# A change to a kernel

A Trainium2 kernel in raw Bass. Each change is traced through the code before it is run; then its result is given, and at the end why.

## The inputs

From the reference program:

~~~python
kernel_name = 'mk_seq_preln_d1_jaxref_r4_da95c1'
_drawn_inputs = setup_inputs
def setup_inputs(seed: int=0):
    np.random.seed(seed)
    _w = jnp.asarray
    def _L0_attn_setup():
        import jax, jax.numpy as jnp
        import numpy as np
        B, S, D = (4, 512, 256)
        key = jax.random.key(seed)
        k1, k2, k3, k4 = jax.random.split(key, 4)
        x = jax.random.normal(k1, (B, S, D), dtype=jnp.float32)
        Qw = jax.random.normal(k2, (D, D), dtype=jnp.float32) / 40
        Kw = jax.random.normal(k3, (D, D), dtype=jnp.float32) / 40
        Vw = jax.random.normal(k4, (D, D), dtype=jnp.float32) / 40
        return {'x': x, 'Qw': Qw, 'Kw': Kw, 'Vw': Vw}
    _L0_attn_in = _L0_attn_setup()
    def _L0_ffn_setup():
        import jax, jax.numpy as jnp
        import numpy as np
        D_IN, D_H, D_OUT = (256, 256, 256)
        D_MOE = 1024
        N_EXPERTS = 8
        TOP_K = 2
        key = jax.random.key(seed)
        ks = jax.random.split(key, 10)
        s = lambda d: 1.0 / np.sqrt(d)
        x = jax.random.normal(ks[0], (2, 512, D_IN), dtype=jnp.float32)
        W_in = jax.random.normal(ks[1], (D_IN, D_H), dtype=jnp.float32) * s(D_IN)
        b_in = jnp.zeros((D_H,), jnp.float32)
        W_gate = jax.random.normal(ks[2], (D_H, N_EXPERTS), dtype=jnp.float32) * s(D_H)
        b_gate = jnp.zeros((N_EXPERTS,), jnp.float32)
        W1 = jax.random.normal(ks[3], (N_EXPERTS, D_H, D_MOE), dtype=jnp.float32) * s(D_H)
        b1 = jnp.zeros((N_EXPERTS, D_MOE), jnp.float32)
        W2 = jax.random.normal(ks[4], (N_EXPERTS, D_MOE, D_H), dtype=jnp.float32) * s(D_MOE)
        b2 = jnp.zeros((N_EXPERTS, D_H), jnp.float32)
        W_out = jax.random.normal(ks[5], (D_H, D_OUT), dtype=jnp.float32) * s(D_H)
        b_out = jnp.zeros((D_OUT,), jnp.float32)
        return {'x': x, 'W_in': W_in, 'b_in': b_in, 'W_gate': W_gate, 'b_gate': b_gate, 'W1': W1, 'b1': b1, 'W2': W2, 'b2': b2, 'W_out': W_out, 'b_out': b_out}
    _L0_ffn_in = _L0_ffn_setup()
    _d = {'L0_attn_x': _L0_attn_in['x'], 'L0_attn_Qw': _L0_attn_in['Qw'], 'L0_attn_Kw': _L0_attn_in['Kw'], 'L0_attn_Vw': _L0_attn_in['Vw'], 'L0_ffn_W_in': _L0_ffn_in['W_in'], 'L0_ffn_b_in': _L0_ffn_in['b_in'], 'L0_ffn_W_gate': _L0_ffn_in['W_gate'], 'L0_ffn_b_gate': _L0_ffn_in['b_gate'], 'L0_ffn_W1': _L0_ffn_in['W1'], 'L0_ffn_b1': _L0_ffn_in['b1'], 'L0_ffn_W2': _L0_ffn_in['W2'], 'L0_ffn_b2': _L0_ffn_in['b2'], 'L0_ffn_W_out': _L0_ffn_in['W_out'], 'L0_ffn_b_out': _L0_ffn_in['b_out']}
    _x0 = _d['L0_attn_x']
    _d['L0_attn_x'] = jax.random.normal(jax.random.fold_in(jax.random.key(seed), 1), (1, 4096, 256), dtype=_x0.dtype)
    del _x0
    return _d
def setup_inputs(seed=0):
    import zlib
    import numpy as np
    out = dict(_drawn_inputs(seed))
    spreads = {'L0_ffn_b_in': (0.0, 0.1),
     'L0_ffn_b_gate': (0.0, 0.1),
     'L0_ffn_b1': (0.0, 0.1),
     'L0_ffn_b2': (0.0, 0.1),
     'L0_ffn_b_out': (0.0, 0.1)}
    factors = {}
    for name, (base, spread) in spreads.items():
        noise = np.random.default_rng([zlib.crc32(name.encode()), seed]).standard_normal(out[name].shape)
        drawn = base * np.exp(spread * noise) if base else spread * noise
        out[name] = jnp.asarray(drawn.astype(out[name].dtype))
    for name, factor in factors.items():
        out[name] = (out[name] * factor).astype(out[name].dtype)
    return out
~~~

## The kernel

This version passes the check below. Parts that the changes do not touch are left out, as marked.

~~~python
from contextlib import ExitStack
import concourse.bass as bass
from concourse import mybir
F32 = mybir.dt.float32
F32R = mybir.dt.float32r
BF16 = mybir.dt.bfloat16
I32 = mybir.dt.int32
U32 = mybir.dt.uint32
ALU = mybir.AluOpType
ACT = mybir.ActivationFunctionType
AX = mybir.AxisListType
P = 128
# ... lines 13 to 19 left out
    pe.matmul(out, w[0], m[1], start=False, stop=False)
    return pe.matmul(out, w[1], m[0], start=False, stop=stop)
# ... lines 22 to 29 stand in the diff
        [lambda h: ("ln2", h, 2)],
        [lambda h: ("fT", h)],
# ... lines 32 to 36 left out
    def ffn_group():
# ... lines 38 to 42 left out
                last_fT = out[0][1]
        if loads < NH and 2 * loads + 1 < fins and loads - 1 <= last_fT:
# ... lines 45 to 50 stand in the diff
        scores = [("qk", s, c) for c in range(nc_of(s))] if s < NT else []
        exps = []
        if 1 <= s <= NT:
            plan.append(("mx", s - 1))
            exps = [("ex", s - 1, c) for c in range(nc_of(s - 1))]
            plan += exps[:2]
            exps = exps[2:]
        if scores:
            plan.append(scores.pop(0))
        if last_pv:
            plan.append(last_pv)
            last_pv = None
        plan += [("fin", i) for i in finished]
# ... lines 64 to 66 left out
        if k < NH:
            ahead = [("xT", k)] if s % 2 == 0 else [("qm", k), ("v", k)]
        if k + 1 < NH:
            if s % 2 == 0:
                ahead = ahead + [("ln1", k + 1, 0)]
            else:
                ahead = [("ln1", k + 1, 1), ahead[0], ("ln1", k + 1, 2), ahead[1]]
# ... lines 74 to 78 left out
        for n, (j, c) in enumerate(slots):
            if scores:
                plan.append(scores.pop(0))
            plan.append(("tp", j, c))
            if exps:
                plan.append(exps.pop(0))
            if last_pv:
                plan.append(last_pv)
            last_pv = ("pv", j, c)
            upto = (n + 1) * len(ahead) // len(slots)
            plan += ahead[placed:upto] + ffn_group()
            placed = upto
# ... lines 91 to 96 stand in the diff
    S, D = x_in.shape[1], x_in.shape[2]
    E, F = W1.shape[0], W1.shape[2]
    K2 = 2
    NT = S // P
    NH = NT // 2
    DC = D // P
    CH = 4 * P
    NCH = S // CH
    HC = F // P
    TS = 2 * P
    REGION = S + TS
    NTILES = (K2 * S + E * (TS - 1)) // TS
    ROW = D + 1
    NOWHERE = 1.0e6
    SCALE = 1.0 / float(D) ** 0.5
    NS = 10
    GW = D + E
    assert D == 256 and E == 8 and F == 1024 and S % CH == 0
    x = x_in.rearrange("a s d -> (a s) d")
    y_out = out.rearrange("a s d -> (a s) d")
    xs = nc.dram_tensor("routed_rows", [E * REGION + TS, ROW], F32).ap()
    yk = nc.dram_tensor("expert_rows", [K2 * S, D], F32).ap()
    x2d = nc.dram_tensor("x_after_attention", [S, D], F32).ap()
    plan = make_plan(NT)
# ... lines 121 to 123 left out
    KINDS = ("wT", "M", "G", "xT", "qm", "v", "fT", "t", "pre")
    HILO = ("M", "xT", "qm", "v", "fT")
    job, hijob = {}, {}
    for it in plan:
        if it[0] in KINDS:
# ... lines 129 to 134 left out
    with ExitStack() as keep:
        def sbk(name, shape, dt):
            return keep.enter_context(nc.sbuf_tensor(name, shape, dt))
        def sem(name):
            return keep.enter_context(nc.semaphore(name))
        ident = sbk("ident", [P, P], F32)
        route_w = sbk("route_w", [P, NT, K2], F32)
        tile_row = sbk("tile_row", [1, NTILES], I32)
        tile_expert = sbk("tile_expert", [1, NTILES], I32)
        pad_row = sbk("pad_row", [1, E], I32)
        scores = sbk("scores", [P, NS, CH], F32)
        assert DC * F == HC * D == 4 * CH and NS >= 10
        w1r0 = scores[:, NS - 8:NS - 4, :].rearrange("p s n -> p (s n)").rearrange("p (c n) -> p c n", c=DC)
# ... lines 148 to 153 stand in the diff
            ps_s = [ctx.enter_context(nc.psum_tensor(f"ps_s{k}", [P, CH], F32)) for k in range(2)]
            ps_t = [ctx.enter_context(nc.psum_tensor(f"ps_t{k}", [P, CH], F32)) for k in range(2)]
            ps_o = [ctx.enter_context(nc.psum_tensor(f"ps_o{k}", [P, CH], F32)) for k in range(2)]
            ps_m = [ctx.enter_context(nc.psum_tensor(f"ps_m{k}", [P, CH], F32)) for k in range(2)]
            xT = [sb(f"xT{k}", [P, DC, S], F32R) for k in "hl"]
# ... lines 159 to 166 left out
            trow = sb("trow", [P, 2, K2, ROW], F32)
            Mw = [sb(f"Mw{k}", [P, DC, D], F32R) for k in "hl"]
            Vws = [sb(f"Vw{k}", [P, DC, D], F32R) for k in "hl"]
            Wi = [sb(f"Wi{k}", [P, DC, GW], F32R) for k in "hl"]
            pad = sb("pad", [P, ROW], F32)
            causal = sb("causal", [P, CH], F32)
            bin_row = sb("bin_row", [P, D], F32)
            bin_col = sb("bin_col", [P, DC], F32)
# ... lines 175 to 177 left out
            before = sb("before", [P, P], BF16)
            ones = sb("ones", [P, P], BF16)
            earlier = sb("earlier", [P, E, E], F32)
            target_i = sb("target_i", [P, NT, K2], I32)
            target = sb("target", [P, NT, K2], F32)
# ... lines 183 to 196 left out
            pick = [sb(f"pick{k}", [P, 2, E], F32) for k in range(K2)]
            prod = sb("prod", [P, K2, 2, E], F32)
            lk = sb("lk", [P, K2, 2], F32)
# ... lines 200 to 206 left out
            posf = sb("posf", [P, 2, K2], F32)
            slot = sb("slot", [P, NT, K2], U32)
            tabe = sb("tabe", [1, 4, E], F32)
            tabj = sb("tabj", [1, E, E], F32)
# ... lines 211 to 224 stand in the diff
            vchain = sem("vchain")
            pchain = sem("pchain")
            var_ready = [sem(f"var_ready{k}") for k in (1, 2)]
            log_done = [sem(f"log_done{k}") for k in (1, 2)]
            rstd_guess = [sem(f"rstd_guess{k}") for k in (1, 2)]
            ln_done = sem("ln_done")
# ... lines 231 to 236 stand in the diff
            scores_full = sem("scores_full")
            scores_out = sem("scores_out")
# ... lines 239 to 252 left out
            scattered = sem("scattered")
            tables = sem("tables")
# ... lines 255 to 261 stand in the diff
                    sp.dma_start(xn[h % 2][:], x[h * 2 * P:(h + 1) * 2 * P, :].rearrange(
# ... lines 263 to 269 stand in the diff
                for c in range(DC):
                    sp.dma_start(bin_col[:, c:c + 1],
                                 b_in[c * P:(c + 1) * P].rearrange("(p a) -> p a", a=1)).then_inc(w_in, 16)
                for h in range(1, 2):
                    load_x(h)
                for it in plan:
                    if it[0] == "xT" and it[1] + 2 < NH:
# ... lines 277 to 287 left out
                    elif it[0] == "ld2" and it[1] < NH - 1:
# ... lines 289 to 293 left out
                        sp.dma_start(xn2[:], x2d[h * 2 * P:(h + 1) * 2 * P, :].rearrange(
                            "(t p) d -> p t d", p=P)).then_inc(x2_ld, 16)
# ... lines 296 to 309 stand in the diff
            @block.gpsimd
            def _(pool):
# ... lines 312 to 316 left out
                link(pool.memset(ident[:], 0.0))
                pool.affine_select(out=ident[:], in_=ident[:], compare_op=ALU.not_equal, fill=1.0, base=0,
                                   pattern=[[-1, P]], channel_multiplier=1).then_inc(consts, 1)
                link(pool.memset(causal[:], 0.0))
                pool.affine_select(out=causal[:, CH - P:], in_=causal[:, CH - P:], compare_op=ALU.is_ge, fill=NEG,
                                   base=0, pattern=[[-1, P]], channel_multiplier=1).then_inc(consts, 1)
                link(pool.memset(before[:], 0.0))
                pool.affine_select(out=before[:], in_=before[:], compare_op=ALU.is_ge, fill=1.0, base=0,
                                   pattern=[[-1, P]], channel_multiplier=1).then_inc(consts, 1)
                pool.memset(ones[:], 1.0).then_inc(consts, 1)
                link(pool.memset(earlier[:], 0.0))
                pool.affine_select(out=earlier[:], in_=earlier[:], compare_op=ALU.is_ge, fill=1.0, base=0,
                                   pattern=[[-1, E], [1, E]], channel_multiplier=0).then_inc(consts, 1)
                pool.iota(target_i[:], pattern=[[2 * P, NT], [1, K2]], base=0,
                          channel_multiplier=2).then_inc(consts, 1)
                pool.iota(base_i[:], pattern=[[REGION, E]], base=0, channel_multiplier=0).then_inc(consts, 1)
                pool.iota(tau_i[:], pattern=[[1, NTILES]], base=0, channel_multiplier=0).then_inc(consts, 1)
                link(pool.memset(pad[:], 0.0))
                pool.memset(pad[:, D:ROW], NOWHERE).then_inc(consts, 1)
                for it in plan:
                    if it[0] == "route" and it[2] == 0:
# ... lines 338 to 341 left out
                        pool.wait_ge(wdone, 1)
                        pool.tensor_copy(trow[:, :, :, D], target[:, 2 * h:2 * h + 2, :]).then_inc(t_ready, 1)
                    elif it[0] == "place" and it[2] == 1:
# ... lines 345 to 347 left out
                        for s in range(2):
                            for k in range(K2):
                                pool.indirect_dma_start(
                                    xs, bass.IndirectOffsetOnAxis(ap=slot[:, 2 * h + s, k:k + 1], axis=0),
                                    trow[:, s, k, :], None, bounds_check=E * REGION - 1).then_inc(scattered, 16)
                pool.wait_ge(scattered, 16 * 2 * K2 * NH)
# ... lines 354 to 362 stand in the diff
                    src = ps_m[job[it] % 2][:, 0:w]
                    if len(dst.shape) == 3:
# ... lines 365 to 371 stand in the diff
                    elif it[0] == "qm":
                        hi(it, QT[it[1] % 2][0][:])
# ... lines 374 to 377 left out
                    elif it[0] == "ex":
                        _, i, c = it
# ... lines 380 to 382 left out
                        p = scores[:, g % NS, 0:w]
                        nc.scalar.activation(p, p, ACT.Exp, bias=negm[:, i:i + 1], scale=SCALE,
                                             accum_out=lsum[:, i, c:c + 1]).then_inc(exp_done, 1)
                    elif it[0] == "tp":
                        _, i, c = it
# ... lines 388 to 392 left out
                        nc.scalar.copy(PT[g % 2][0][:, 0:w], ps_t[g % 2][:, 0:w]).then_inc(pt_hi, 1)
                    elif it[0] in ("ln1", "ln2") and it[2] == 1:
# ... lines 395 to 398 left out
                        nc.scalar.activation(nw[k][:, 2, :], nw[k][:, 1, :], ACT.Exp,
                                             scale=-0.5).then_inc(rstd_guess[k], 1)
# ... lines 401 to 406 stand in the diff
                    n = job[it]
# ... lines 408 to 418 stand in the diff
                                at = ce * D + cd * P
                                last = pe.transpose(ps[:, at:at + P], wraw[it[1]][:, cd, ce * P:(ce + 1) * P],
                                                    ident[:])
                        last.then_inc(misc_full, 1)
                    elif kind == "M":
                        pe.wait_ge(misc_done, job[("wT", 1)] + 1)
                        ps = bank(it)
                        for cd in range(DC):
                            for ce in range(DC):
                                last = pe.matmul(ps[:, cd * D:(cd + 1) * D], wTr[0][:, ce, cd * P:(cd + 1) * P],
                                                 wTr[1][:, ce, :], start=(ce == 0), stop=(ce == DC - 1))
                        last.then_inc(misc_full, 1)
# ... lines 431 to 437 stand in the diff
                                last = pe.matmul(ps[:, cd * E:(cd + 1) * E], w, wg[:, ce, :],
                                                 start=(ce == 0), stop=(ce == DC - 1))
                        last.then_inc(misc_full, 1)
                    elif kind in ("xT", "fT"):
                        h = it[1]
                        if kind == "xT":
# ... lines 444 to 446 left out
                        src = xn[h % 2] if kind == "xT" else xn2
                        ps = bank(it)
                        for s in range(2):
                            for c in range(DC):
                                at = c * 2 * P + s * P
                                last = pe.transpose(ps[:, at:at + P], src[:, s, c * P:(c + 1) * P], ident[:])
                        last.then_inc(misc_full, 1)
                    elif kind == "qm":
                        h = it[1]
                        pe.wait_ge(misc_done, max(job[("xT", h)], job[("M", 0)]) + 1)
                        ps = bank(it)
                        for c2 in range(DC):
                            for c1 in range(DC):
                                last = mm3(pe, ps[:, c2 * D:(c2 + 1) * D],
                                           [m[:, c1, c2 * P:(c2 + 1) * P] for m in Mw],
                                           [t[:, c1, h * 2 * P:(h + 1) * 2 * P] for t in xT],
                                           c1 == 0, c1 == DC - 1)
# ... lines 464 to 470 stand in the diff
                                at = (2 * h + s) * P
                                last = mm3(pe, ps[:, s * D:(s + 1) * D], [t[:, c, at:at + P] for t in xT],
                                           [w[:, c, :] for w in Vws], c == 0, c == DC - 1)
                        last.then_inc(misc_full, 1)
# ... lines 475 to 481 stand in the diff
                                       [w[:, c, :] for w in Wi], c == 0, c == DC - 1)
                        last.then_inc(misc_full, 1)
                    elif kind == "pre":
                        h = it[1]
                        pe.wait_ge(sel_ready, h + 1)
                        ps = bank(it)
# ... lines 488 to 490 left out
                    elif kind == "qk":
                        _, i, c = it
                        g = chunk0[i] + c
                        w, wide = width(i, c)
                        if c == 0:
                            pe.wait_ge(misc_done, job[("qm", i // 2)] + 1)
# ... lines 497 to 499 left out
                        for d in range(DC):
                            last = mm3(pe, ps_s[g % 2][:, 0:wide], [q[:, d, at:at + P] for q in QT[i // 2 % 2]],
                                       [t[:, d, c * CH:c * CH + wide] for t in xT], d == 0, d == DC - 1)
                        last.then_inc(scores_full, 1)
                    elif kind == "tp":
                        _, i, c = it
# ... lines 506 to 510 left out
                        for k in range(w // P):
                            last = pe.transpose(ps_t[g % 2][:, k * P:(k + 1) * P],
                                                scores[:, g % NS, k * P:(k + 1) * P], ident[:])
                        last.then_inc(pt_full, 1)
                    elif kind == "pv":
                        _, i, c = it
# ... lines 517 to 529 left out
            def _(dve):
# ... lines 531 to 535 left out
                def layernorm(k, h, src, dst, ready, piece):
# ... lines 537 to 545 left out
                    elif piece == 2:
# ... lines 547 to 550 left out
                        for s in range(2):
                            last = dve.tensor_scalar(dst[:, s, :], src[s], mv[k][:, s, 0:1], y[:, s:s + 1],
                                                     ALU.subtract, ALU.mult)
                        last.then_inc(ready, 1)
                def lo(it, dst, hi_part):
                    dve.wait_ge(misc_hi, hijob[it] + 1)
                    src = ps_m[job[it] % 2][:, 0:dst.free_size()].rearrange("p (c n) -> p c n", c=dst.shape[1])
# ... lines 558 to 581 stand in the diff
                    elif kind == "M":
                        lo(it, Mw[1][:], Mw[0][:])
                    elif kind == "G":
# ... lines 585 to 587 left out
                        link(dve.tensor_copy(Wi[0][:, :, D:GW], g2))
                        dve.tensor_tensor(Wi[1][:, :, D:GW], g2, f32(Wi[0][:, :, D:GW]),
                                          ALU.subtract).then_inc(wdone, 1)
# ... lines 591 to 593 left out
                    elif kind == "ln1":
# ... lines 595 to 597 left out
                    elif kind == "ln2":
                        h = it[1]
                        if h < NH - 1:
# ... lines 601 to 608 left out
                    elif kind == "xT":
                        at = slice(it[1] * 2 * P, (it[1] + 1) * 2 * P)
                        lo(it, xT[1][:, :, at], xT[0][:, :, at])
                    elif kind == "qm":
# ... lines 613 to 619 left out
                    elif kind == "qk":
                        _, i, c = it
# ... lines 622 to 624 left out
                        if g >= NS:
                            dve.wait_ge(pt_full, g - NS + 1)
# ... lines 627 to 636 left out
                    elif kind == "tp":
                        _, i, c = it
# ... lines 639 to 641 left out
                        dve.tensor_tensor(PT[g % 2][1][:, 0:w], ps_t[g % 2][:, 0:w],
                                          f32(PT[g % 2][0][:, 0:w]), ALU.subtract).then_inc(pt_lo, 1)
# ... lines 644 to 653 left out
                    elif kind == "t":
                        _, h, s = it
                        if s == 0 and h >= 1:
                            dve.wait_ge(scattered, 16 * 2 * K2 * h)
# ... lines 658 to 671 left out
                    elif kind == "route" and it[2] == 1:
                        link(dve.tensor_reduce(rank[:], cmp[:, 0], AX.X, ALU.add))
                        dve.tensor_scalar(sel[:], rank[:], float(K2), None, ALU.is_lt).then_inc(sel_ready, 1)
# ... lines 675 to 677 left out
                    elif kind == "route":
# ... lines 679 to 682 left out
                        dve.tensor_tensor(gd[:], lk[:, 1, :], lk[:, 0, :], ALU.subtract).then_inc(gate_diff, 1)
                    elif kind == "pre":
# ... lines 685 to 691 left out
                        if it[1] == NH - 1:
                            dve.tensor_copy(pad_row[:], cnt[0:1, :]).then_inc(counted, 1)
# ... lines 694 to 731 left out
                dve.tensor_scalar(tile_row[:], part, float(E * REGION), None, ALU.min).then_inc(tables, 1)
# ... lines 733 to 741 left out
        with ExitStack() as ctx:
            def sb(name, shape, dt):
                return ctx.enter_context(nc.sbuf_tensor(name, shape, dt))
# ... lines 745 to 747 left out
            ps_e = [[ctx.enter_context(nc.psum_tensor(f"ps_e{p}{s}", [P, CH], F32)) for s in range(2)]
# ... lines 749 to 792 left out
            def _(sp):
                def load(t, p, head):
                    r = sp.snap(sp.value_load(tile_row[0:1, bass.ds(t, 1)], min_val=0, max_val=E * REGION))
                    e = sp.snap(sp.value_load(tile_expert[0:1, bass.ds(t, 1)], min_val=0, max_val=E - 1))
                    if not head:
                        done = sp.snap(t - 1)
                        q1 = sp.snap(DC * (t - 1))
                        q2 = sp.snap(HQ * (t - 1))
                        sp.wait_ge(xt_full, done)
                        sp.wait_ge(idx_done, done)
                    sp.dma_start(xr[p][:], xs[bass.ds(r, TS), :].rearrange("(a q) d -> q a d", q=P))\
                      .then_inc(in_x[p], 16)
                    if not head:
                        sp.wait_ge(w1_lo, q1)
                    sp.dma_start(w1r[p], W1[bass.ds(e, 1), :, :].rearrange("a (c q) n -> q (a c) n", q=P))\
                      .then_inc(in_w1[p], 16)
                    if not head:
                        sp.wait_ge(w2_lo, q2)
                    sp.dma_start(w2r[p], W2[bass.ds(e, 1), :, :].rearrange("a (q c) n -> q (a c) n", c=HC))\
                      .then_inc(in_w2[p], 16)
                    if not head:
                        sp.wait_ge(e_out, done)
                    sp.dma_start(b1s[p][:], b1[bass.ds(e, 1), :].rearrange("a (q c) -> q (a c)", c=HC))\
                      .then_inc(in_b[p], 16)
                    sp.dma_start(b2s[p][:], b2[bass.ds(e, 1), :].partition_broadcast(P).rearrange(
                        "q a n -> q (a n)")).then_inc(in_b[p], 16)
                sp.dma_start(xr[0][:], xs[0:TS, :].rearrange("(a q) d -> q a d", q=P)).then_inc(in_x[0], 16)
# ... lines 820 to 829 left out
            def _(pool):
                def store(t, p, head):
# ... lines 832 to 837 left out
                    for s in range(2):
                        pool.indirect_dma_start(
                            yk, bass.IndirectOffsetOnAxis(ap=eidx[p][:, s:s + 1], axis=0), esb[p][:, s, :], None,
                            bounds_check=K2 * S - 1, oob_is_err=False).then_inc(e_stored[p], 16)
# ... lines 842 to 846 left out
            def _(act):
# ... lines 848 to 852 left out
                def split_w2(t, p, q):
                    if q == 0:
                        act.wait_ge(in_w2[p], 16 * (half(t) + 1))
                    nc.scalar.copy(w2[p][0][:, 2 * q:2 * q + 2, :], w2r[p][:, 2 * q:2 * q + 2, :]).then_inc(w2_hi, 1)
                def rows_hi(t):
                    act.wait_ge(xt_full, t + 1)
                    nc.scalar.copy(xrT[0][:], ps_x[:].rearrange("q (c n) -> q c n", c=DC)).then_inc(xt_hi, 1)
# ... lines 860 to 887 left out
                nc.scalar.copy(wo[0][:], wor[:]).then_inc(wo_hi, 1)
            @block.tensor
            def _(pe):
                def rows(t, p, head):
# ... lines 892 to 894 left out
                    for s in range(2):
                        for c in range(DC):
                            at = c * TS + s * P
                            last = pe.transpose(ps_x[:, at:at + P], xr[p][:, s, c * P:(c + 1) * P], ident[:])
                    last.then_inc(xt_full, 1)
                def tile(t, p, first, head, last_tile):
                    for q in range(HQ):
# ... lines 902 to 908 left out
                        for k in range(2):
                            h = 2 * q + k
                            for c in range(DC):
                                last = mm3(pe, ps_h[q % 2][:, k * TS:(k + 1) * TS], [w[:, c, h, :] for w in w1[p]],
# ... lines 913 to 916 left out
                    for q in range(HQ):
# ... lines 918 to 922 left out
                        for h in (2 * q, 2 * q + 1):
                            for s in range(2):
# ... lines 925 to 930 stand in the diff
                n = (NTILES - 3) // 2
                with pe.Fori(0, n) as j:
# ... lines 933 to 937 left out
            def _(dve):
                def split_w1(t, p, c):
                    dve.wait_ge(w1_hi, DC * t + (c + 1))
                    dve.tensor_tensor(w1[p][1][:, c].rearrange("q h m -> q m h"),
                                      w1r[p][:, c, :].rearrange("q (m h) -> q m h", h=HC),
                                      f32(w1[p][0][:, c]).rearrange("q h m -> q m h"),
                                      ALU.subtract).then_inc(w1_lo, 1)
                def split_w2(t, p, q):
                    dve.wait_ge(w2_hi, HQ * t + (q + 1))
                    at = slice(2 * q, 2 * q + 2)
                    dve.tensor_tensor(w2[p][1][:, at, :], w2r[p][:, at, :], f32(w2[p][0][:, at, :]),
                                      ALU.subtract).then_inc(w2_lo, 1)
                def rows_lo(t):
                    dve.wait_ge(xt_hi, t + 1)
                    dve.tensor_tensor(xrT[1][:], ps_x[:].rearrange("q (c n) -> q c n", c=DC), f32(xrT[0][:]),
                                      ALU.subtract).then_inc(xt_lo, 1)
                def tile(t, p, head, last):
                    for q in range(HQ):
# ... lines 956 to 959 left out
                        dve.tensor_tensor(midT[1][:, at, :], mid[:, at, :], f32(midT[0][:, at, :]),
                                          ALU.subtract).then_inc(mid_lo, 1)
# ... lines 962 to 986 left out
        with ExitStack() as ctx:
            def sb(name, shape, dt):
                return ctx.enter_context(nc.sbuf_tensor(name, shape, dt))
            NB, NR = 6, 3
            ps_c = [ctx.enter_context(nc.psum_tensor(f"ps_c{k}", [P, CH], F32)) for k in range(NR)]
            ps_y = [ctx.enter_context(nc.psum_tensor(f"ps_y{k}", [P, CH], F32)) for k in range(NR)]
            yt = [sb(f"yt{p}", [P, 2, K2, D], F32) for p in range(NB)]
            part = [sb(f"part{p}", [P, 2, D], F32) for p in range(NR)]
            moe = [sb(f"moe{p}", [P, 2, D], F32) for p in range(NR)]
            moeT = [[sb(f"moeT{p}{k}", [P, DC, 2, P], F32R) for k in "hl"] for p in range(NR)]
            res = [sb(f"res{p}", [P, 2, D], F32) for p in range(NR)]
            f32 = lambda ap: ap.bitcast(F32)
            wo_lo = sem("wo_lo")
            y_in = [sem(f"y_in{p}") for p in range(NB)]
            part_done = sem("part_done")
            moe_done = sem("moe_done")
# ... lines 1003 to 1007 left out
            res_done = sem("res_done")
            stored = [sem(f"stored{p}") for p in range(NR)]
            block = ctx.enter_context(nc.Block())
            def rows_of(dram, h):
# ... lines 1012 to 1026 stand in the diff
            def _(pool):
                pool.wait_ge(wo_in, 32)
                pool.wait_ge(xall_in, 16 * (NT // XG))
                for h in range(NH):
                    xt = xall[:, 2 * h:2 * h + 2, :]
                    pool.tensor_tensor(xt, xt,
                                       bo[:].unsqueeze(1).to_broadcast([P, 2, D]), ALU.add).then_inc(xb_done, 1)
            @block.scalar
            def _(act):
                def weigh(h):
                    act.wait_ge(y_in[h % NB], 16 * (h // NB + 1))
                    if h >= NR:
                        act.wait_ge(moe_done, h - NR + 1)
                    for t in range(2):
                        last = nc.scalar.activation(part[h % NR][:, t, :], yt[h % NB][:, t, 0, :], ACT.Copy,
# ... lines 1042 to 1045 left out
                for h in range(NH):
                    if h + 2 < NH:
                        weigh(h + 2)
                    act.wait_ge(mt_full, h + 1)
                    if h >= NR:
                        act.wait_ge(y_full, h - NR + 1)
                    nc.scalar.copy(moeT[h % NR][0][:].rearrange("p c t m -> p (c t m)"),
# ... lines 1053 to 1058 stand in the diff
                        if h >= NR:
                            pe.wait_ge(mt_lo, h - NR + 1)
                        for c in range(DC):
                            for t in range(2):
                                at = (c * 2 + t) * P
                                last = pe.transpose(ps_c[h % NR][:, at:at + P], moe[h % NR][:, t, c * P:(c + 1) * P],
                                                    ident[:])
                        last.then_inc(mt_full, 1)
                    if h >= 1:
# ... lines 1068 to 1071 left out
                        if k >= NR:
                            pe.wait_ge(res_done, k - NR + 1)
                        for t in range(2):
                            for c in range(DC):
                                last = mm3(pe, ps_y[k % NR][:, t * D:(t + 1) * D],
                                           [m[:, c, t, :] for m in moeT[k % NR]],
# ... lines 1078 to 1080 left out
            def _(dve):
                def weigh(h):
                    b = h % NB
                    if h >= NR:
                        dve.wait_ge(mt_full, h - NR + 1)
                    dve.wait_ge(part_done, h + 1)
                    for t in range(2):
                        last = dve.scalar_tensor_tensor(moe[h % NR][:, t, :], yt[b][:, t, 1, :],
                                                        route_w[:, 2 * h + t, 1:2], part[h % NR][:, t, :],
                                                        ALU.mult, ALU.add)
                    last.then_inc(moe_done, 1)
                dve.wait_ge(wo_hi, 1)
                dve.tensor_tensor(wo[1][:], wor[:], f32(wo[0][:]), ALU.subtract).then_inc(wo_lo, 1)
                weigh(0)
                for h in range(NH + 1):
                    if h + 1 < NH:
                        weigh(h + 1)
                    if h < NH:
                        dve.wait_ge(mt_hi, h + 1)
                        dve.tensor_tensor(moeT[h % NR][1][:].rearrange("p c t m -> p (c t m)"), ps_c[h % NR][:],
                                          f32(moeT[h % NR][0][:]).rearrange("p c t m -> p (c t m)"),
                                          ALU.subtract).then_inc(mt_lo, 1)
                    if h >= 1:
# ... lines 1104 to 1106 left out
                        if k >= NR:
                            dve.wait_ge(stored[k % NR], 16 * (k // NR))
                        dve.tensor_tensor(res[k % NR][:].rearrange("p t d -> p (t d)"), ps_y[k % NR][:],
                                          xall[:, 2 * k:2 * k + 2, :].rearrange("p t d -> p (t d)"),
                                          ALU.add).then_inc(res_done, 1)
# ... lines 1112 to 1125 left out
    for i, (shape, dtype) in enumerate(_OUTS):
# ... lines 1127 to 1132 left out
~~~

## The check

Each version is built for the chip and then run in the instruction-level simulator with its race detector on. The run must end, and the outputs must be finite and agree with the reference within bounds. A version can fail by a data race, a semaphore race, a deadlock, NaN or inf, wrong values, a read of memory that it has not written, or a refusal by the build. The simulator fills memory that was never written with NaN and refuses most reads of bytes that still belong to an earlier tile. The race detector takes semaphore waits and drains, with what follows from them, as order. Queue order serves between TensorE's matmuls and transposes, except in the row-tile case below; on another engine it does not order a compute instruction's write after an earlier compute instruction's read, whatever the distance. It also counts as data races, when nothing orders them, two engines on one PSUM bank and 32-partition quadrant, reads included; two matmuls from different row tiles of one tiling mode into one bank and quadrant; and two Pool instructions in which different Q7 cores both read or both write the same 16 partitions, the cores being counted from each operand's start partition. A wait on an engine's compute instruction covers its earlier compute instructions. Most reads of SBUF or PSUM bytes last written under another tensor's name are refused, padding included.

## Change 1, to the kernel above

~~~diff
--- before.py
+++ after.py
@@ -22,8 +22,8 @@
 def make_plan(NT):
     NH = NT // 2
     nc_of = lambda i: i // 4 + 1
-    plan = [("wT", 0), ("ln1", 0, 0), ("wT", 1), ("ln1", 0, 1), ("wT", 2), ("ln1", 0, 2), ("M", 0), ("xT", 0),
-            ("G", 0), ("qm", 0), ("v", 0)] + [("ln1", 1, k) for k in range(3)]
+    plan = [("wT", 0), ("ln1", 0, 0), ("ln1", 0, 1), ("wT", 1), ("ln1", 0, 2), ("M", 0), ("xT", 0), ("Vw", 0),
+            ("ln1", 1, 0), ("ln1", 1, 1), ("qm", 0), ("ln1", 1, 2), ("v", 0)]
     groups = [[g(h) for g in group] for h in range(NH) for group in (
         [lambda h: ("ln2", h, 0)],
         [lambda h: ("ln2", h, 1)],
@@ -45,6 +45,7 @@
             out = out + [("ld2", loads)]
             loads += 1
         return out
+    late = [("Wi", 0), ("wT", 2), ("G", 0)]
     next_b, last_pv, finished = 0, None, []
     s = 0
     while next_b < NT or groups or finished:
@@ -91,6 +92,8 @@
         plan += ahead[placed:] + scores + exps
         if not slots:
             plan += ffn_group()
+        plan += late[:1]
+        late = late[1:]
         s += 1
     return plan
 def build_kernel(nc, x_in, Qw, Kw, Vw, W_in, b_in, W_gate, b_gate, W1, b1, W2, b2, W_out, b_out, out):
@@ -148,6 +151,9 @@
         w2r0 = scores[:, NS - 4:NS, :].rearrange("p s n -> p (s n)").rearrange("p (c n) -> p c n", c=HC)
         in_w1 = [sem(f"in_w1{p}") for p in range(2)]
         in_w2 = [sem(f"in_w2{p}") for p in range(2)]
+        def keep_warm(pe, bank, n):
+            for _ in range(n):
+                pe.matmul(bank[:, 0:P], ident[:], ident[:], start=True, stop=True)
         with ExitStack() as ctx:
             def sb(name, shape, dt):
                 return ctx.enter_context(nc.sbuf_tensor(name, shape, dt))
@@ -211,14 +217,15 @@
             base255 = sb("base255", [P, E], F32)
             tabi = sb("tabi", [1, E], I32)
             f32 = lambda ap: ap.bitcast(F32)
-            wraw = [scores[:, k, :].rearrange("p (c n) -> p c n", c=DC) for k in range(4)]
-            wTr = [scores[:, 4 + k, :].rearrange("p (c n) -> p c n", c=DC) for k in range(3)]
-            bin_wide = scores[:, 7, 0:DC * P].rearrange("p (c n) -> p c n", c=DC)
+            wraw = [scores[:, NS - 1 - k, :].rearrange("p (c n) -> p c n", c=DC) for k in (3, 2, 0, 4)]
+            wTr = [scores[:, NS - 1 - k, :].rearrange("p (c n) -> p c n", c=DC) for k in (5, 6, 1)]
+            bin_wide = scores[:, NS - 8, 0:DC * P].rearrange("p (c n) -> p c n", c=DC)
             flat = scores[0:1, :, :].rearrange("p s n -> p (s n)")
             oneh = flat[:, 0:2 * NTILES * E].rearrange("p (k t e) -> p k t e", k=2, e=E)
             tabf = flat[:, 2 * NTILES * E:2 * NTILES * E + 4 * NTILES].rearrange("p (k t) -> p k t", k=4)
             assert 2 * NTILES * E + 4 * NTILES <= (NS - 8) * CH
             w_in = sem("w_in")
+            attn_w_in = sem("attn_w_in")
             x_ld = [sem(f"x_ld{p}") for p in range(2)]
             res_ld = [sem(f"res_ld{p}") for p in range(2)]
             consts = sem("consts")
@@ -231,6 +238,7 @@
             ln2_done = sem("ln2_done")
             wcast = sem("wcast")
             wdone = sem("wdone")
+            vw_lo = sem("vw_lo")
             misc_full = sem("misc_full")
             misc_hi = sem("misc_hi")
             misc_done = sem("misc_done")
@@ -255,7 +263,11 @@
             counted = sem("counted")
             padded = sem("padded")
             block = ctx.enter_context(nc.Block())
-            N_W = 9
+            N_W = 6
+            pad2 = pad[:].unsqueeze(1).to_broadcast([P, 2, ROW])
+            def padding(eng, e):
+                r = eng.snap(eng.value_load(pad_row[0:1, e:e + 1], min_val=0, max_val=E * REGION - TS))
+                eng.dma_start(xs[bass.ds(r, TS), :].rearrange("(p a) d -> p a d", a=2), pad2).then_inc(padded, 16)
             @block.sync
             def _(sp):
                 def load_x(h):
@@ -263,7 +275,8 @@
                         "(t p) d -> p t d", p=P)).then_inc(x_ld[h % 2], 16)
                 load_x(0)
                 for k, w in enumerate((Qw, Kw, W_in, Vw)):
-                    sp.dma_start(wraw[k], w.rearrange("(c p) n -> p c n", p=P)).then_inc(w_in, 16)
+                    sp.dma_start(wraw[k], w.rearrange("(c p) n -> p c n", p=P)).then_inc(
+                        w_in if k == 2 else attn_w_in, 16)
                 sp.dma_start(wg[:], W_gate.rearrange("(c p) n -> p c n", p=P)).then_inc(w_in, 16)
                 sp.dma_start(bin_row[:], rows_bcast(b_in, P)).then_inc(w_in, 16)
                 sp.dma_start(bgate[:], rows_bcast(b_gate, P)).then_inc(w_in, 16)
@@ -296,14 +309,11 @@
                 sp.wait_ge(pt_full, chunk0[NT])
                 sp.dma_start(w1r0, W1[0].rearrange("(c p) n -> p c n", p=P)).then_inc(in_w1[0], 16)
                 sp.dma_start(w2r0, W2[0].rearrange("(p c) n -> p c n", c=HC)).then_inc(in_w2[0], 16)
-                pad2 = pad[:].unsqueeze(1).to_broadcast([P, 2, ROW])
                 sp.dma_start(xs[E * REGION:E * REGION + TS, :].rearrange("(p a) d -> p a d", a=2),
                              pad2).then_inc(padded, 16)
                 sp.wait_ge(counted, 1)
-                for e in range(E):
-                    r = sp.snap(sp.value_load(pad_row[0:1, e:e + 1], min_val=0, max_val=E * REGION - TS))
-                    sp.dma_start(xs[bass.ds(r, TS), :].rearrange("(p a) d -> p a d", a=2),
-                                 pad2).then_inc(padded, 16)
+                for e in range(E // 2):
+                    padding(sp, e)
                 for p in range(2):
                     sp.wait_ge(x2_stored[p], 16 * NH)
                 sp.wait_ge(padded, 16 * (E + 1))
@@ -354,9 +364,6 @@
             @block.scalar
             def _(act):
                 act.preload_act_table_set("natural_log_exp_and_others")
-                act.wait_ge(w_in, 16 * N_W)
-                nc.scalar.copy(Vws[0][:], wraw[3]).then_inc(wcast, 1)
-                nc.scalar.copy(Wi[0][:, :, 0:D], wraw[2]).then_inc(wcast, 1)
                 def hi(it, dst):
                     act.wait_ge(misc_full, job[it] + 1)
                     w = dst.free_size()
@@ -365,7 +372,13 @@
                         src = src.rearrange("p (c n) -> p c n", c=dst.shape[1])
                     nc.scalar.copy(dst, src).then_inc(misc_hi, 1)
                 for it in plan:
-                    if it[0] == "M":
+                    if it[0] == "Vw":
+                        act.wait_ge(attn_w_in, 16 * 3)
+                        nc.scalar.copy(Vws[0][:], wraw[3]).then_inc(wcast, 1)
+                    elif it[0] == "Wi":
+                        act.wait_ge(w_in, 16 * N_W)
+                        nc.scalar.copy(Wi[0][:, :, 0:D], wraw[2]).then_inc(wcast, 1)
+                    elif it[0] == "M":
                         hi(it, Mw[0][:])
                     elif it[0] == "xT":
                         hi(it, xT[0][:, :, it[1] * 2 * P:(it[1] + 1) * 2 * P])
@@ -401,6 +414,9 @@
                     elif it[0] == "route" and it[2] == 2:
                         act.wait_ge(gate_diff, it[1] + 1)
                         nc.scalar.activation(ge[:], gd[:], ACT.Exp).then_inc(gate_exp, 1)
+                act.wait_ge(counted, 1)
+                for e in range(E // 2, E):
+                    padding(nc.scalar, e)
             @block.tensor
             def _(pe):
                 def bank(it):
@@ -408,11 +424,16 @@
                     if n >= 2:
                         pe.wait_ge(misc_done, n - 1)
                     return ps_m[n % 2]
-                pe.wait_ge(w_in, 16 * N_W)
+                pe.wait_ge(consts, 1)
+                keep_warm(pe, ps_o[0], 16)
                 pe.wait_ge(consts, 9)
                 for it in plan:
                     kind = it[0]
                     if kind == "wT":
+                        if it[1] == 0:
+                            pe.wait_ge(attn_w_in, 16 * 3)
+                        elif it[1] == 2:
+                            pe.wait_ge(w_in, 16 * N_W)
                         ps = bank(it)
                         for ce in range(DC):
                             for cd in range(DC):
@@ -431,7 +452,7 @@
                     elif kind == "G":
                         pe.wait_ge(misc_done, job[("wT", 2)] + 1)
                         ps = bank(it)
-                        pe.wait_ge(wdone, 2)
+                        pe.wait_ge(wdone, 3)
                         for cd in range(DC + 1):
                             for ce in range(DC):
                                 w = wTr[2][:, ce, cd * P:(cd + 1) * P] if cd < DC else bin_wide[:, ce, :]
@@ -464,7 +485,7 @@
                         last.then_inc(misc_full, 1)
                     elif kind == "v":
                         h = it[1]
-                        pe.wait_ge(wdone, 4)
+                        pe.wait_ge(vw_lo, 1)
                         ps = bank(it)
                         for s in range(2):
                             for c in range(DC):
@@ -475,7 +496,7 @@
                     elif kind == "t":
                         _, h, s = it
                         pe.wait_ge(misc_done, job[("fT", h)] + 1)
-                        pe.wait_ge(wdone, 6)
+                        pe.wait_ge(wdone, 5)
                         ps = bank(it)
                         for c in range(DC):
                             last = mm3(pe, ps[:, 0:GW], [t[:, c, s * P:(s + 1) * P] for t in x2T],
@@ -558,24 +579,25 @@
                     dve.tensor_tensor(dst, src, f32(hi_part), ALU.subtract).then_inc(misc_done, 1)
                 dve.wait_ge(consts, 9)
                 dve.tensor_copy(target[:], target_i[:]).then_inc(wdone, 1)
-                dve.wait_ge(w_in, 16 * N_W)
-                last = None
-                for c in range(DC):
-                    last = dve.tensor_copy(bin_wide[:, c, :], bin_col[:, c:c + 1].to_broadcast([P, P]))
-                last.then_inc(wdone, 1)
                 dve.tensor_copy(tau[:], tau_i[:])
                 dve.tensor_scalar(base255[:], base_i[:], -float(TS - 1), None, ALU.add)
                 dve.tensor_copy(base[:], base_i[:]).then_inc(wdone, 1)
-                dve.wait_ge(wdone, 3)
+                dve.wait_ge(wdone, 2)
                 link(dve.tensor_copy(cnt[:], base[:]))
-                dve.wait_ge(wcast, 1)
-                dve.tensor_tensor(Vws[1][:], wraw[3], f32(Vws[0][:]), ALU.subtract).then_inc(wdone, 1)
-                dve.wait_ge(wcast, 2)
-                dve.tensor_tensor(Wi[1][:, :, 0:D], wraw[2], f32(Wi[0][:, :, 0:D]),
-                                  ALU.subtract).then_inc(wdone, 1)
                 for it in plan:
                     kind = it[0]
-                    if kind == "wT":
+                    if kind == "Vw":
+                        dve.wait_ge(wcast, 1)
+                        dve.tensor_tensor(Vws[1][:], wraw[3], f32(Vws[0][:]), ALU.subtract).then_inc(vw_lo, 1)
+                    elif kind == "Wi":
+                        dve.wait_ge(w_in, 16 * N_W)
+                        for c in range(DC):
+                            last = dve.tensor_copy(bin_wide[:, c, :], bin_col[:, c:c + 1].to_broadcast([P, P]))
+                        last.then_inc(wdone, 1)
+                        dve.wait_ge(wcast, 2)
+                        dve.tensor_tensor(Wi[1][:, :, 0:D], wraw[2], f32(Wi[0][:, :, 0:D]),
+                                          ALU.subtract).then_inc(wdone, 1)
+                    elif kind == "wT":
                         dve.wait_ge(misc_full, job[it] + 1)
                         dve.tensor_copy(wTr[it[1]], ps_m[job[it] % 2][:].rearrange("p (c n) -> p c n", c=DC))\
                            .then_inc(misc_done, 1)
@@ -925,6 +947,7 @@
                                 last = mm3(pe, ps_e[p][s][:, 0:D], [m[:, h, s * P:(s + 1) * P] for m in midT],
                                            [w[:, h, :] for w in w2[p]], h == 0, h == HC - 1)
                     last.then_inc(e_full, 1)
+                keep_warm(pe, ps_e[0][0], 24)
                 rows(0, 0, True)
                 tile(0, 0, True, True, False)
                 tile(1, 1, False, True, False)
@@ -1012,15 +1035,19 @@
                 return dram[h * 2 * P:(h + 1) * 2 * P, :].rearrange("(t p) d -> p t d", p=P)
             @block.sync
             def _(sp):
-                for h in range(NH + NB):
+                def load(h):
                     if h >= NB:
-                        k = h - NB
-                        sp.wait_ge(res_done, k + 1)
-                        sp.dma_start(rows_of(y_out, k), res[k % NR][:]).then_inc(stored[k % NR], 16)
-                    if h < NH:
-                        sp.dma_start(yt[h % NB][:].rearrange("p t k d -> p t (k d)"),
-                                     yk[h * 4 * P:(h + 1) * 4 * P, :].rearrange(
-                                         "(t p k) d -> p t (k d)", p=P, k=K2)).then_inc(y_in[h % NB], 16)
+                        sp.wait_ge(moe_done, h - NB + 1)
+                    sp.dma_start(yt[h % NB][:].rearrange("p t k d -> p t (k d)"),
+                                 yk[h * 4 * P:(h + 1) * 4 * P, :].rearrange(
+                                     "(t p k) d -> p t (k d)", p=P, k=K2)).then_inc(y_in[h % NB], 16)
+                for h in range(NB):
+                    load(h)
+                for k in range(NH):
+                    if k + NB < NH + 2 and k >= 2:
+                        load(k + NB - 2)
+                    sp.wait_ge(res_done, k + 1)
+                    sp.dma_start(rows_of(y_out, k), res[k % NR][:]).then_inc(stored[k % NR], 16)
                 for p in range(NR):
                     sp.wait_ge(stored[p], 16 * ((NH - p + NR - 1) // NR))
             @block.gpsimd
@@ -1053,6 +1080,7 @@
                                    ps_c[h % NR][:]).then_inc(mt_hi, 1)
             @block.tensor
             def _(pe):
+                keep_warm(pe, ps_c[0], 24)
                 for h in range(NH + 1):
                     if h < NH:
                         pe.wait_ge(moe_done, h + 1)
~~~

### Trace

1. The hunks in order.
- `make_plan`: a new prologue with `("Vw", 0)`. `late = [("Wi", 0), ("wT", 2), ("G", 0)]` is spent one item per turn of the `while`.
- `keep_warm`: fp32 matmuls of `ident` into columns 0:128 of a bank.
- `wraw`, `wTr`, `bin_wide` move to other slots of `scores`. New semaphores are `attn_w_in` and `vw_lo`; `N_W` becomes 6.
- `padding`: regions 0..3 go to SP, 4..7 to the scalar queue.
- ACT and DVE: the Vw and Wi work moves into plan items.
- PE: new waits, and wdone thresholds 2→3, 6→5, 4→`vw_lo`. Warm matmuls go to `ps_o[0]`, `ps_e[0][0]`, `ps_c[0]`.
- Last phase: SP's `yt` loads and `res` stores are reordered.

2. Load counts. `attn_w_in` gets Qw, Kw and Vw, which is 48, and every wait on it is `16 * 3`, so no partial count is used. `w_in` gets W_in, wg, bin_row, bgate and two bin_col pieces: 6 increments of 16, which equals `N_W`. The old 9 was these six plus Qw, Kw and Vw. This closes.

3. `wdone` by hand. The target copy gives 1 and the base copy gives 2; DVE itself waits for 2. In Wi, bin_wide gives 3 and the low half of Wi gives 4. The last G subtract gives 5. PE's G waits for 3, which covers bin_wide, and `t` waits for 5. The Pool wait for 1 still means target. `vw_lo` reaches 1 after the subtract, which itself waits `wcast` 1. `wcast` 2 comes from ACT's Wi copy. The order of items agrees on all engines because all walk one plan.

4. Warm matmuls. `consts` 1 follows the affine_select of ident, the first increment on Pool. `ps_o[0]` is used next by pv on PE itself, with `start=True` matmuls in queue order. At the other two sites the matmuls stand first on PE in the phase, and the first reader of each bank waits on a later PE increment. Operands are fp32 from SBUF and the output is 128 fp32 columns in one bank. These are legal.

5. Slot map with NS = 10. `wraw` with k in (3,2,0,4) gives Qw slot 6, Kw slot 7, W_in slot 9, Vw slot 5. `wTr` with k in (5,6,1) gives slots 4, 3, 8. `bin_wide` is `scores[:, NS - 8, 0:DC * P]`, so slot 2, columns 0:256. Which of these outlive the prologue? Qw, Kw, Vw and `wTr[0]`, `wTr[1]` are all consumed by wT 0/1, M and Vw before turn s = 0. W_in (slot 9), `wTr[2]` (slot 8) and `bin_wide` (slot 2) live on through `late`.

6. When does each late item run? `plan += late[:1]` stands at the end of the body, just before `s += 1`. So Wi ends turn 0, wT 2 ends turn 1, and G ends turn 2.

7. When do score chunks reach those slots? `nc_of = i // 4 + 1`, one chunk each for i = 0..3, and `scores = [("qk", s, c) ...]` is popped once in every turn before anything at the end. The slot is `g % NS` with `g = chunk0[i] + c`. Turn 0 writes g = 0, slot 0. Turn 1 writes g = 1, slot 1. Turn 2 writes g = 2, slot 2. Slots 8 and 9 are reached only some turns later: chunk0[4] = 4, chunk0[5] = 6, chunk0[6] = 8, so slot 8 is taken in turn 6. W_in and `wTr[2]` are therefore free of trouble; by then DVE has waited `misc_full` of wT 2 and of G.

8. Slot 2 in turn 2. The plan holds `("qk", 2, 0)` and later `("G", 0)`. On DVE the qk item moves `ps_s[0]` into the chunk's slot, since ACT's exp then works in place on `scores[:, g % NS, 0:w]`. Block 2 spans three tiles of columns, so the write covers bin_wide's 0:256. PE reads the same bytes in G: `bin_wide[:, ce, :]` for cd = DC. Does anything put G's read before DVE's write? DVE's qk needs `scores_full` 3, incremented by PE before G in its queue, and `if g >= NS` is false for g = 2. DVE's wait on `misc_full` for G comes only at DVE's own G item, after its qk item. So no printed line protects the read.

9. Does anything put the write before the read? PE's G waits `misc_done` for wT 2 (turn 1), `wdone` 3 (turn 0) and the bank's job two back. Turn 1 has qm, v, wT 2 and turn 2 has an xT, so G's bank wait reaches only wT 2. DVE's increments for all of these precede its qk of g = 2. The tp of turn 2 needs an exp of block 0 or 1, which depends on DVE work before that qk. A `scores_out` wait for g = 2 belongs to a later qk. The lines building `slots` are left out. If a pv inside turn 2 waited on a `pt_lo` from the same turn, the write would be ordered first, and G would read raw scores in place of b_in: wrong gate bias, finite. With one tp per early turn, which `last_pv` suggests, no such chain exists, and the two accesses are unordered.

10. Remaining places. Padding: ACT waits `counted` 1, which DVE gives after its `consts` 9 wait, so `pad` is written. ACT may issue DMA, and four increments each side plus the spill region make `16 * (E + 1)`.
Last phase: `load(0..5)` come first, then k = 2 loads h = 6 into yt[0] after `moe_done` 1. That DVE op reads yt[0] itself and waits `part_done`, so ACT's read is covered too. The last load is k = NH - 5, h = NH - 1, from `k + NB < NH + 2`. Each store still waits `res_done` k + 1. No circular wait appears.

11. Weighing. The one fault is bin_wide in slot 2 while G has moved behind qk of block 2. Both orders are bad: unordered it is a data race between DVE's write and PE's read of SBUF, and if a left-out line orders the write first, values are wrong. No deadlock or build refusal is seen. The forecast is a data race on `scores` slot 2, with wrong values second.

Verdict before the run: it fails with a data race (chance of passing: 7 in 100).

### Result

The version failed with a data race.

~~~text
RaceCondition: Single-core race (core 0)
READ(scores) without proper synchronization with prior op WRITE(scores) which is DVE instruction #58, but this READ is only synchronized with DVE instructions through #55.
Prior Instruction I-6537 : DVE TENSOR_TENSOR_REDUCE_ADD_MAX wait:S[scores_full]>=3 out=[dt.float32@scores_set+1024:[[5120, 128], [1, 384]], dt.float32@mxs_set+16:[[256, 128], [1, 1]]] in=[dt.float32@ps_s0_set:[[512, 128], [1, 384]], dt.float32@causal_set+128:[[512, 128], [1, 384]], -300000000000000000000000000000000000000, 1] isa_opcode=174 verify=True op_name=TENSOR_TENSOR_REDUCE_ADD_MAX rd1_en=True subdim=0 shape=CustomDveShape.TTSS imm2=0.0 row=1 perf_max=0 stateful=False 
Current Instruction I-1892 :  PE Matmult out=[dt.float32@ps_m1_set+16:[[512, 128], [1, 8]]] in=[dt.float32@wg_set:[[16, 128], [1, 8]], dt.float32@scores_set+1024:[[5120, 128], [1, 128]]] start_tensor_calc=True stop_tensor_calc=False tile_size=(128, 128) tile_position=(0, 0) 
~~~

## Trying a fix

Step 8 found this. `scores_set+1024` is slot 2; DVE #58, waiting `scores_full` 3, writes block 2's 384 columns. The PE matmul into `ps_m1` column 16 is G's `cd == DC` bias product. Slot `NS - 3`, Kw's until `("wT", 1)`, stays unused until chunk 7.

~~~diff
--- before.py
+++ after.py
@@ -220,5 +220,5 @@
             wraw = [scores[:, NS - 1 - k, :].rearrange("p (c n) -> p c n", c=DC) for k in (3, 2, 0, 4)]
             wTr = [scores[:, NS - 1 - k, :].rearrange("p (c n) -> p c n", c=DC) for k in (5, 6, 1)]
-            bin_wide = scores[:, NS - 8, 0:DC * P].rearrange("p (c n) -> p c n", c=DC)
+            bin_wide = scores[:, NS - 3, 0:DC * P].rearrange("p (c n) -> p c n", c=DC)
             flat = scores[0:1, :, :].rearrange("p s n -> p (s n)")
             oneh = flat[:, 0:2 * NTILES * E].rearrange("p (k t e) -> p k t e", k=2, e=E)
~~~

DVE writes `bin_wide` in Wi after its `misc_full` wait for `("wT", 1)`, which covers PE's reads of Kw. Chunk 7 belongs to turn 5, and DVE has by then waited `misc_full` of G from turn 2. No count or space total changes. The remaining risk is a second fault that the first one hid, in left-out lines, the ACT padding queue or the reordered last phase; it weighs little. Chance of passing: 88 in 100.

The patched version passed the check.

The run confirms that `bin_wide` in `NS - 3` clears the race and that the check finds no second fault; the patched version was not run on a chip. It cures the fault: no wait is added. Slot 6, Qw's until `("wT", 0)`, would by the code serve as well. No run tested the padding split or the reordered loads alone.

## Why change 1 failed

A read needs a semaphore order with another engine's write to the same bytes: the Trainium skill's page "Trainium Architecture — The Big Picture" says that engines synchronize only through semaphores. Before the change, `bin_wide` was slot 7 and G stood in the prologue, so DVE's G item waited for PE before any chunk was written. On a chip, G could read scores in place of `b_in` (not run).

The trace in hindsight. The verdict was right. Step 8 decided it, with the slot map of step 5 and the turn count of step 6. Step 7 is false in "popped once in every turn": a turn with `s >= NT` has no scores, and from turn 4 on, while `s < NT`, a block has two chunks or more and the turn places them all. The conclusion for slot 2 does not depend on it. Step 9 rested on left-out lines for `k` and `slots`, naming the jobs of turns 1 and 2. The message settles its open doubt: the write was not ordered before the read, so the wrong-values branch did not apply.

To carry over. When a late use of a temporary that borrows a ring slot is moved into the main loop, compute the turn in which the ring first writes that slot and check that the last read, on its own engine, is ordered before it.
